# A change to a kernel

A Trainium2 kernel in raw Bass. Each change is traced through the code before it is run; then its result is given, and at the end why.

## The inputs

From the reference program:

~~~python
kernel_name = 'mk_lm_tower_d1_tok_ids1024_r4_bd1f98'
~~~

The reference program's inputs, by name, type and shape:

~~~text
x: int32 [32, 128]
L0_tok_emb0: float32 [5000, 256]
L0_tok_emb1: float32 [5000, 64]
L0_tok_emb2: float32 [40000, 16]
L0_tok_emb3: float32 [217735, 4]
L0_tok_proj0: float32 [256, 256]
L0_tok_proj1: float32 [256, 64]
L0_tok_proj2: float32 [256, 16]
L0_tok_proj3: float32 [256, 4]
L0_attn_W_kqv: float32 [256, 768]
L0_attn_b_kqv: float32 [768]
L0_attn_W_proj: float32 [256, 256]
L0_attn_b_proj: float32 [256]
L0_attn_slopes: float32 [16]
L0_ffn_gate_weight: float32 [32, 256]
L0_ffn_gate_up_proj: float32 [32, 384, 256]
L0_ffn_down_proj: float32 [32, 256, 192]
~~~

## The kernel

This version passes the check below. Parts that the changes do not touch are left out, as marked.

~~~python
import concourse.bass as bass
from concourse import mybir
from contextlib import ExitStack
def kernel_body(
    nc: bass.Bass,
    tokens: bass.AP,
    emb0: bass.AP,
    emb1: bass.AP,
    emb2: bass.AP,
    emb3: bass.AP,
    proj0: bass.AP,
    proj1: bass.AP,
    proj2: bass.AP,
    proj3: bass.AP,
    w_kqv: bass.AP,
    b_kqv: bass.AP,
    w_proj: bass.AP,
    b_proj: bass.AP,
    slopes: bass.AP,
    gate_weight: bass.AP,
    gate_up_proj: bass.AP,
    down_proj: bass.AP,
    out: bass.AP,
):
    fp32, bf16, i32 = mybir.dt.float32, mybir.dt.bfloat16, mybir.dt.int32
    ALU = mybir.AluOpType
    ACT = mybir.ActivationFunctionType
    AX = mybir.AxisListType
    P = 128
    NB, S = tokens.shape
    DM = emb0.shape[1]
    KC = DM // P
    NTOK = NB * S
    EMBS = [emb0, emb1, emb2, emb3]
    PROJS = [proj0, proj1, proj2, proj3]
    WIDTHS = [e.shape[1] for e in EMBS]
    STARTS = [sum(WIDTHS[:n]) for n in range(4)]
    FIRST_ID = [sum(e.shape[0] for e in EMBS[:n]) for n in range(4)]
    EW = sum(WIDTHS)
    ER = EW - KC * P
    H = slopes.shape[0]
    D = DM // H
    NC = 4
    HC = H // NC
    PAIRS = P // (2 * D)
    NE, F2, _ = gate_up_proj.shape
    F = F2 // 2
    F1 = F - P
    CAP = 256
    CC = CAP // P
    XW = DM + NE
    NEG = 1e30
    BIG = float(1 << 24)
    EPS = 1e-5
    QSCALE = -float(D) ** -0.5
    def head_of(c, j):
        return (j // 2) * 2 * PAIRS + 2 * c + j % 2
    xrow = nc.dram_tensor("xrow", (NTOK + CAP, XW), fp32).ap()
    counts_dram = nc.dram_tensor("counts_dram", (NB, NE, S), bf16).ap()
    ctx = ExitStack()
    with ctx:
        def sb(name, shape, dt=fp32):
            return ctx.enter_context(nc.sbuf_tensor(name, shape, dt))
        def pb(name, shape, dt=fp32):
            return ctx.enter_context(nc.psum_tensor(name, shape, dt))
        def sem(name):
            return ctx.enter_context(nc.semaphore(name))
# ... lines 68 to 76 left out
        minus_half = sb("minus_half", [P, 1])
# ... lines 78 to 101 left out
        wproj = sb("wproj", [P, KC, DM])
# ... lines 103 to 106 left out
        h_all = sb("h_all", [P, NB, DM])
        hb = sb("hb", [P, 2, DM])
        st1 = sb("st1", [P, 2, 6])
        mv1 = sb("mv1", [P, 2, 2])
        ve1 = sb("ve1", [P, 2, 1])
        rs1 = sb("rs1", [P, 2, 1])
# ... lines 113 to 122 left out
        yT = sb("yT", [P, 2, DM])
        h1 = sb("h1", [P, 2, DM])
        st2 = sb("st2", [P, 2, 6])
        mv2 = sb("mv2", [P, 2, 2])
        ve2 = sb("ve2", [P, 2, 1])
        rs2 = sb("rs2", [P, 2, 1])
        xr = sb("xr", [P, 2, XW])
# ... lines 130 to 134 left out
        ex = sb("ex", [P, 2, NE])
        mask = sb("mask", [P, 2, NE], bf16)
        seen = sb("seen", [P, 2, NE], bf16)
        exm = sb("exm", [P, 2, NE])
        esum = sb("esum", [P, 2, 1])
        rsum = sb("rsum", [P, 2, 1])
# ... lines 141 to 150 left out
        before = sb("before", [NB, 2, CAP])
# ... lines 152 to 179 left out
        yT_ps, ln1T_ps = bank[5][:, 0:DM], bank[5][:, 0:DM]
        proj_ps = bank[6][:, 0:DM]
# ... lines 182 to 207 left out
        h_copied = sem("h_copied")
        st1_done = sem("st1_done")
        mv1_done = sem("mv1_done")
        var1_ready = sem("var1_ready")
        rs1_ready = sem("rs1_ready")
        hb_ready = sem("hb_ready")
# ... lines 214 to 228 left out
        y_ready = sem("y_ready")
        yT_done = sem("yT_done")
        yT_copied = sem("yT_copied")
        proj_done = sem("proj_done")
        h1_ready = sem("h1_ready")
        st2_done = sem("st2_done")
        mv2_done = sem("mv2_done")
        var2_ready = sem("var2_ready")
        rs2_ready = sem("rs2_ready")
# ... lines 238 to 241 left out
        logit_copied = sem("logit_copied")
# ... lines 243 to 247 left out
        ex_ready = sem("ex_ready")
        exm_ready = sem("exm_ready")
        rsum_ready = sem("rsum_ready")
        row_ready = sem("row_ready")
        cnt_done = sem("cnt_done")
        cnt_copied = sem("cnt_copied")
        h1_out = [sem(f"h1_out{n}") for n in range(2)]
        row_out = [sem(f"row_out{n}") for n in range(2)]
# ... lines 256 to 286 left out
        AHEAD, BEHIND = 3, 3
        FULL_LO, FULL_HI = BEHIND + 1, NB - AHEAD - 1
        def steps(eng, step):
            for i in range(-AHEAD, FULL_LO):
                step(i, i % 2, lambda lag, i=i: 0 <= i + lag < NB)
            with eng.Fori(FULL_LO // 2, FULL_HI // 2) as t:
                for par in range(2):
                    step(2 * t + par, par, lambda lag: True)
            for i in range(FULL_HI, NB + BEHIND):
                step(i, i % 2, lambda lag, i=i: 0 <= i + lag < NB)
        def known(v):
            return isinstance(v, int)
        def wait(eng, s, v):
            if not known(v) or v > 0:
                eng.wait_ge(s, v)
        @block.sync
        def _(sp):
# ... lines 304 to 310 left out
            sp.dma_start(wkqv[:], w_kqv.rearrange("(c p) n -> p c n", p=P)).then_inc(weights_in, 16)
            sp.dma_start(wproj[:], w_proj.rearrange("(c p) n -> p c n", p=P)).then_inc(weights_in, 16)
            sp.dma_start(vbias[:], b_kqv[2 * DM:3 * DM].partition_broadcast(P)).then_inc(weights_in, 16)
            sp.dma_start(pbias[:], b_proj.partition_broadcast(P)).then_inc(weights_in, 16)
            sp.wait_ge(zeros_ready, 1)
            sp.dma_start(xrow[NTOK:NTOK + CAP, :].rearrange("(c p) w -> p c w", p=P), zeros[:]).then_inc(spare_out, 16)
            sp.dma_start(out[NTOK:NTOK + CAP, :].rearrange("(c p) w -> p c w", p=P),
                         zeros[:, :, 0:DM]).then_inc(spare_out, 16)
            def step(i, par, has):
                if has(-1):
                    b, p = i - 1, 1 - par
                    wait(sp, h1_ready, b + 1)
                    sp.dma_start(out[bass.ds(b * S, S), :], h1[:, p, :]).then_inc(h1_out[p], 16)
                if has(-2):
                    b, p = i - 2, par
                    wait(sp, row_ready, b + 1)
                    sp.dma_start(xrow[bass.ds(b * S, S), :], xr[:, p, :]).then_inc(row_out[p], 16)
                if has(-3):
                    b, p = i - 3, 1 - par
                    wait(sp, cnt_copied, b + 1)
                    sp.dma_start(counts_dram[bass.ds(b, 1), :, :].rearrange("b e s -> e (b s)"),
                                 cnt[:, p, :]).then_inc(cnt_out[p], 16)
            steps(sp, step)
# ... lines 334 to 338 left out
            def load(e, p, t):
                if not (known(e) and e < 2):
                    wait(sp, guT_done, e - 1)
                    wait(sp, dnT_done, e - 1)
                rows = gate_up_proj[bass.ds(e, 1), :, :].rearrange("e (a f) h -> f (e a) h", a=2)
                sp.dma_start(gu[:, p, 0:3:2, :], rows[0:P, :, :]).then_inc(gu_in[p], 16)
                for a in range(2):
                    sp.dma_start(gu[a * F1:(a + 1) * F1, p, 1, :], rows[P:F, a, :]).then_inc(gu_in[p], 16)
                sp.dma_start(dn[:, p, :, :], down_proj[bass.ds(e, 1), :, :].rearrange("e (c p) f -> p (e c) f", p=P)
                             ).then_inc(dn_in[p], 16)
# ... lines 349 to 356 left out
        def _(pool):
            nc.gpsimd.memset(ident[:], 0.0).then_inc(pool_step, 1)
            nc.gpsimd.memset(upper_f[:], 1.0).then_inc(pool_step, 1)
            nc.gpsimd.memset(minus_half[:], -0.5)
            nc.gpsimd.iota(rel_i[:], pattern=[[1, S]], base=0, channel_multiplier=-1)
# ... lines 362 to 364 left out
            nc.gpsimd.iota(slotp_i[:], pattern=[[P, CC]], base=0, channel_multiplier=1)
            pool.wait_ge(pool_step, 2)
            nc.gpsimd.affine_select(out=ident[:], in_=ident[:], compare_op=ALU.not_equal, fill=1.0, base=0,
                                    pattern=[[-1, P]], channel_multiplier=1)
            nc.gpsimd.affine_select(out=upper_f[:], in_=upper_f[:], compare_op=ALU.is_ge, fill=0.0, base=0,
                                    pattern=[[1, P]], channel_multiplier=-1).then_inc(pool_const, 1)
            def prepare_gather(b, p, t):
                wait(pool, embT_done, b - 1)
                wait(pool, gathered[p], 64 * t)
                nc.gpsimd.tensor_copy(idx[:, p, :], ids_all[:, bass.ds(b, 1), :].rearrange("p b n -> p (b n)")
                                      ).then_inc(idx_copied, 1)
                nc.gpsimd.memset(emb[:, p, :], 0.0).then_inc(emb_clear, 1)
                wait(pool, emb_clear, b + 1)
                wait(pool, idx_copied, b + 1)
            def gather(p):
                for n in range(4):
                    nc.gpsimd.indirect_dma_start(
                        out=emb[:, p, STARTS[n]:STARTS[n] + WIDTHS[n]], out_offset=None, in_=EMBS[n],
                        in_offset=bass.IndirectOffsetOnAxis(ap=idx[:, p, n:n + 1], axis=0),
                        bounds_check=EMBS[n].shape[0] - 1, oob_is_err=False).then_inc(gathered[p], 16)
            def step(i, par, has, t):
                if has(-1):
                    b, p = i - 1, 1 - par
                    wait(pool, var2_ready, b + 1)
                    nc.gpsimd.tensor_tensor(rs2[:, p, :], ve2[:, p, :], minus_half[:], ALU.pow).then_inc(rs2_ready, 1)
                if has(2):
                    b, p = i + 2, par
                    wait(pool, var1_ready, b + 1)
                    nc.gpsimd.tensor_tensor(rs1[:, p, :], ve1[:, p, :], minus_half[:], ALU.pow).then_inc(rs1_ready, 1)
                if has(3):
                    prepare_gather(i + 3, 1 - par, t(3))
                if has(0):
                    b, p = i, par
                    wait(pool, h1_ready, b - 1)
                    nc.gpsimd.tensor_tensor(hb[:, p, :], h_all[:, bass.ds(b, 1), :].rearrange("p b n -> p (b n)"),
                                            pbias[:], ALU.add).then_inc(hb_ready, 1)
                if has(3):
                    gather(1 - par)
            pool.wait_ge(ids_ready, 1)
            pool.wait_ge(weights_in, 64)
            for i in range(-AHEAD, FULL_LO):
                step(i, i % 2, lambda lag, i=i: 0 <= i + lag < NB, lambda lag, i=i: (i + lag) // 2)
            with pool.Fori(FULL_LO // 2, FULL_HI // 2) as t:
                for par in range(2):
                    step(2 * t + par, par, lambda lag: True, lambda lag: t + (par + lag) // 2)
            for i in range(FULL_HI, NB + BEHIND):
                step(i, i % 2, lambda lag, i=i: 0 <= i + lag < NB, lambda lag, i=i: (i + lag) // 2)
            pool.wait_ge(spare_out, 32)
            for n in range(2):
                pool.wait_ge(row_out[n], 16 * NB // 2)
                pool.wait_ge(h1_out[n], 16 * NB // 2)
            def fetch(e, p, t):
                wait(pool, rows_ready, e + 1)
                wait(pool, xg_in[p], 16 * CC * t)
                wait(pool, xgT_done, e - 1)
                wait(pool, wcol_ready, e - 1)
                nc.gpsimd.tensor_copy(gidx[:, p, :], rows_all[:, bass.ds(e, 1), :].rearrange("p e c -> p (e c)")
                                      ).then_inc(gidx_copied, 1)
                pool.wait_ge(spare_out, 32)
                wait(pool, gidx_copied, e + 1)
                for c in range(CC):
                    nc.gpsimd.indirect_dma_start(
                        out=xg[:, p, c, :], out_offset=None, in_=xrow,
                        in_offset=bass.IndirectOffsetOnAxis(ap=gidx[:, p, c:c + 1], axis=0),
                        bounds_check=NTOK + CAP - 1, oob_is_err=False).then_inc(xg_in[p], 16)
            def add(e, p, t):
                if known(e) and e == 0:
                    pass
                else:
                    wait(pool, added[1 - p], 16 * CC * (t + p))
                nc.gpsimd.tensor_copy(sidx[:, p, :], rows_all[:, bass.ds(e, 1), :].rearrange("p e c -> p (e c)")
                                      ).then_inc(sidx_copied, 1)
                pool.wait_ge(spare_out, 32)
                wait(pool, eo_ready, e + 1)
                wait(pool, sidx_copied, e + 1)
                for c in range(CC):
                    nc.gpsimd.indirect_dma_start(
                        out=out, out_offset=bass.IndirectOffsetOnAxis(ap=sidx[:, p, c:c + 1], axis=0),
                        in_=eo[:, p, c, :], in_offset=None, bounds_check=NTOK + CAP - 1, oob_is_err=True,
                        compute_op=ALU.add).then_inc(added[p], 16)
            fetch(0, 0, 0)
            fetch(1, 1, 0)
# ... lines 447 to 453 left out
        def _(act):
            def exps(i, p, c):
                wait(act, min_ready, NC * i + c + 1)
                for j in range(HC):
                    last = nc.scalar.activation(sc[:, p, c, j, :], sc[:, p, c, j, :], ACT.Exp,
                                                bias=mn[:, p, c, j:j + 1], scale=-1.0)
                last.then_inc(prob_ready, 1)
            def probT_copy(i, c):
                wait(act, probT_done, NC * i + c + 1)
                wait(act, pv_done, NC * i + c - 1)
                nc.scalar.copy(pT[:, c % 2, :, :], probT_ps[c % 2][:].rearrange("p (j s) -> p j s", j=HC)
                               ).then_inc(probT_copied, 1)
            def step(i, par, has):
                if has(2):
                    b, p = i + 2, par
                    wait(act, embT_done, b + 1)
                    nc.scalar.copy(embT[:, p, 0:KC * P], embT_ps[:, 0:KC * P])
                    nc.scalar.copy(embT[0:ER, p, KC * P:], embT_ps[0:ER, KC * P:(KC + 1) * P]).then_inc(embT_copied, 1)
                if has(0):
                    exps(i, par, 0)
                if has(-1):
                    b, p = i - 1, 1 - par
                    wait(act, yT_done, b + 1)
                    nc.scalar.copy(yT[:, p, :], yT_ps).then_inc(yT_copied, 1)
                if has(2):
                    b = i + 2
                    wait(act, h_done, b + 1)
                    nc.scalar.copy(h_all[:, bass.ds(b, 1), :].rearrange("p b n -> p (b n)"), h_ps).then_inc(h_copied, 1)
                if has(0):
                    exps(i, par, 1)
                    exps(i, par, 2)
                if has(1):
                    b, p = i + 1, 1 - par
                    wait(act, ln1T_done, b + 1)
                    nc.scalar.copy(ln1T[:, p, :], ln1T_ps).then_inc(ln1T_copied, 1)
                if has(0):
                    probT_copy(i, 0)
                    exps(i, par, 3)
                    probT_copy(i, 1)
                if has(-2):
                    b, p = i - 2, par
                    wait(act, ln2T_done, b + 1)
                    nc.scalar.copy(ln2T[:, p, :], ln2T_ps).then_inc(ln2T_copied, 1)
                if has(0):
                    probT_copy(i, 2)
                    probT_copy(i, 3)
                if has(-2):
                    b, p = i - 2, par
                    wait(act, nmax_ready, b + 1)
                    nc.scalar.activation(ex[:, p, :], logits[:, p, :], ACT.Exp, bias=nmax[:, p, :]).then_inc(ex_ready, 1)
            steps(act, step)
            def weights(e, p):
                wait(act, guT_done, e + 1)
                nc.scalar.copy(guT[:, p, 0, :], guT_ps[0][:, 0:F2])
                wait(act, dnT_done, e + 1)
                nc.scalar.copy(dnT[:, p, 0, :], dnT_ps[:, 0:DM])
                nc.scalar.copy(dnT[0:F1, p, 1, :], dnT_ps[0:F1, DM:2 * DM]).then_inc(wT_copied_act, 1)
                wait(act, xgT_done, e + 1)
                nc.scalar.copy(xgT[:, p, :, :], xgT_ps[:].rearrange("p (c s) -> p c s", c=KC)).then_inc(xgT_copied, 1)
            def silus(e):
                wait(act, gate_done, 3 * e + 2)
                wait(act, hT_ready, e)
                nc.scalar.activation(silu_a[:], gate_ps, ACT.Silu)
                nc.scalar.activation(silu_b[:], mixed_ps[0:F1, :], ACT.Silu).then_inc(silu_ready, 1)
# ... lines 518 to 526 left out
        def _(dve):
            v = nc.vector
            chain = [0]
            def link(ins):
                chain[0] += 1
                ins.then_inc(dve_step, 1)
                dve.wait_ge(dve_step, chain[0])
# ... lines 534 to 556 left out
            link(last)
            v.tensor_tensor(ids_all[:].rearrange("p b n -> p n b"), low[:], shifted[:], ALU.add).then_inc(ids_ready, 1)
            dve.wait_ge(setup_T, 2)
            v.tensor_copy(projT[:], bank[0][:].rearrange("p (c n) -> p c n", c=KC))
# ... lines 561 to 575 left out
            for c in range(NC):
                for j in range(HC):
                    last = v.tensor_tensor(bias_neg[:, c, j, :], bias_neg[:, c, j, :], rel[:], ALU.add)
            last.then_inc(setup_ready, 1)
            dve.wait_ge(setup_ready, 1)
            def scores(i, p, c):
                n = NC * i + c
                wait(dve, score_done, n + 1)
                if c == 0:
                    wait(dve, pv_done, NC * (i - 1))
                v.tensor_tensor(sc[:, p, c, :, :], score_ps[c % 2][:].rearrange("p (j s) -> p j s", j=HC),
                                bias_neg[:, c, :, :], ALU.add).then_inc(score_read, 1)
                wait(dve, score_read, n + 1)
                v.tensor_reduce(mn[:, p, c, :], sc[:, p, c, :, :], axis=AX.X, op=ALU.min).then_inc(min_ready, 1)
            def variance(st, mv, ve, b, mv_done, var_ready):
                v.bn_aggr(mv, st).then_inc(mv_done, 1)
                wait(dve, mv_done, b + 1)
                v.tensor_scalar(ve, mv[:, 1:2], EPS, None, ALU.add).then_inc(var_ready, 1)
            def step(i, par, has, t):
                if has(-1):
                    b, p = i - 1, 1 - par
                    wait(dve, pv_done, NC * (b + 1))
                    v.reciprocal(rden[:, p, :], y_ps[:, :, D:D + 1].rearrange("p h o -> p (h o)")).then_inc(rden_ready, 1)
                    wait(dve, rden_ready, b + 1)
                    wait(dve, yT_done, b - 1)
                    v.tensor_tensor(y[:, p, :].rearrange("p (h d) -> p h d", h=H), y_ps[:, :, 0:D],
                                    rden[:, p, :].unsqueeze(2).to_broadcast([P, H, D]), ALU.mult).then_inc(y_ready, 1)
                if has(0):
                    scores(i, par, 0)
                    scores(i, par, 1)
                    scores(i, par, 2)
                if has(2):
                    b, p = i + 2, par
                    wait(dve, h_copied, b + 1)
                    v.bn_stats(st1[:, p, :], h_all[:, bass.ds(b, 1), :].rearrange("p b n -> p (b n)")).then_inc(st1_done, 1)
                    wait(dve, st1_done, b + 1)
                if has(0):
                    scores(i, par, 3)
                if has(2):
                    variance(st1[:, p, :], mv1[:, p, :], ve1[:, p, :], b, mv1_done, var1_ready)
                if has(-1):
                    b, p = i - 1, 1 - par
                    wait(dve, proj_done, b + 1)
                    wait(dve, hb_ready, b + 1)
                    wait(dve, h1_out[p], 16 * t(-1))
                    v.tensor_tensor(h1[:, p, :], proj_ps, hb[:, p, :], ALU.add).then_inc(h1_ready, 1)
                    wait(dve, h1_ready, b + 1)
                    v.bn_stats(st2[:, p, :], h1[:, p, :]).then_inc(st2_done, 1)
                    wait(dve, st2_done, b + 1)
                if has(1):
                    b, p = i + 1, 1 - par
                    wait(dve, qk_done, b + 1)
                    wait(dve, score_done, NC * (b - 1))
                    v.tensor_tensor(qT[:, p, :, :], q_ps, qbias[:].unsqueeze(2).to_broadcast([P, KC, S]), ALU.add)
                    v.scalar_tensor_tensor(kT[:, p, :, 0, :], k_ps, even[:],
                                           kbias_even[:].unsqueeze(2).to_broadcast([P, KC, S]), ALU.mult, ALU.add)
                    v.scalar_tensor_tensor(kT[:, p, :, 1, :], k_ps, odd[:],
                                           kbias_odd[:].unsqueeze(2).to_broadcast([P, KC, S]), ALU.mult, ALU.add
                                           ).then_inc(qk_ready, 1)
                if has(-1):
                    b, p = i - 1, 1 - par
                    variance(st2[:, p, :], mv2[:, p, :], ve2[:, p, :], b, mv2_done, var2_ready)
                if has(1):
                    b, p = i + 1, 1 - par
                    wait(dve, v_done, b + 1)
                    wait(dve, pv_done, NC * (b - 1))
                    v.tensor_tensor(vv[:, p, :, 0:D], v_ps.rearrange("p (h d) -> p h d", h=H),
                                    vbias[:].rearrange("p (h d) -> p h d", h=H), ALU.add).then_inc(v_ready, 1)
                if has(2):
                    b, p = i + 2, par
                    wait(dve, rs1_ready, b + 1)
                    wait(dve, ln1T_done, b - 1)
                    v.tensor_scalar(ln1[:, p, :], h_all[:, bass.ds(b, 1), :].rearrange("p b n -> p (b n)"),
                                    mv1[:, p, 0:1], rs1[:, p, :], ALU.subtract, ALU.mult).then_inc(ln1_ready, 1)
                if has(-1):
                    b, p = i - 1, 1 - par
                    wait(dve, rs2_ready, b + 1)
                    wait(dve, row_out[p], 16 * t(-1))
                    v.tensor_scalar(xr[:, p, 0:DM], h1[:, p, :], mv2[:, p, 0:1], rs2[:, p, :],
                                    ALU.subtract, ALU.mult).then_inc(ln2_ready, 1)
                if has(-2):
                    b, p = i - 2, par
                    wait(dve, logit_done, b + 1)
                    v.tensor_copy(logits[:, p, :], logit_ps).then_inc(logit_copied, 1)
                    wait(dve, logit_copied, b + 1)
                if has(-3):
                    b, p = i - 3, 1 - par
                    wait(dve, cnt_done, b + 1)
                    wait(dve, cnt_out[p], 16 * t(-3))
                    v.tensor_scalar(cnt[:, p, :], cnt_ps, float(CAP), None, ALU.min).then_inc(cnt_copied, 1)
                if has(-2):
                    b, p = i - 2, par
                    v.max(top8[:, p, :], logits[:, p, :]).then_inc(top8_ready, 1)
                    wait(dve, top8_ready, b + 1)
                    v.tensor_scalar(nmax[:, p, :], top8[:, p, 0:1], -1.0, None, ALU.mult).then_inc(nmax_ready, 1)
                    v.match_replace(rest[:, p, :], top8[:, p, :], logits[:, p, :], -3e38).then_inc(rest_ready, 1)
                    wait(dve, rest_ready, b + 1)
                    wait(dve, cnt_done, b - 1)
                    v.tensor_tensor(mask[:, p, :], logits[:, p, :], rest[:, p, :], ALU.not_equal).then_inc(mask_ready, 1)
                    wait(dve, mask_ready, b + 1)
                    wait(dve, seen_ready, b)
                    wait(dve, cnt_done, b)
                    v.tensor_tensor(seen[:, p, :], seen[:, 1 - p, :], mask[:, p, :], ALU.add).then_inc(seen_ready, 1)
                    wait(dve, ex_ready, b + 1)
                    v.scalar_tensor_tensor(exm[:, p, :], ex[:, p, :], 1.0, mask[:, p, :], ALU.mult, ALU.mult,
                                           accum_out=esum[:, p, :]).then_inc(exm_ready, 1)
                    wait(dve, exm_ready, b + 1)
                    v.reciprocal(rsum[:, p, :], esum[:, p, :]).then_inc(rsum_ready, 1)
                    wait(dve, rsum_ready, b + 1)
                    v.tensor_scalar(xr[:, p, DM:XW], exm[:, p, :], rsum[:, p, :], None, ALU.mult).then_inc(row_ready, 1)
            for i in range(-AHEAD, FULL_LO):
                step(i, i % 2, lambda lag, i=i: 0 <= i + lag < NB, lambda lag, i=i: (i + lag) // 2)
            with dve.Fori(FULL_LO // 2, FULL_HI // 2) as t:
                for par in range(2):
                    step(2 * t + par, par, lambda lag: True, lambda lag: t + (par + lag) // 2)
            for i in range(FULL_HI, NB + BEHIND):
                step(i, i % 2, lambda lag, i=i: 0 <= i + lag < NB, lambda lag, i=i: (i + lag) // 2)
            dve.wait_ge(cum_in, 32)
            def spread(e, p):
                wait(dve, onehot_ready, e - 1)
                v.tensor_scalar(before[:, p, :], slot_row[:], cum_p[:, bass.ds(e, 1), S - 1:S].rearrange("b e s -> b (e s)"),
                                None, ALU.is_lt).then_inc(before_ready, 1)
                wait(dve, before_ready, e + 1)
                wait(dve, rows_done, e - 1)
                v.scalar_tensor_tensor(onehot[:, p, :], slot_row[:],
                                       cum[:, bass.ds(e, 1), S - 1:S].rearrange("b e s -> b (e s)"),
                                       before[:, p, :], ALU.is_lt, ALU.subtract).then_inc(onehot_ready, 1)
            cumrow_ps = eo_ps[:, 0:CC * S].rearrange("p (c s) -> p c s", c=CC)
            base_ps = eo_ps[:, CC * S:CC * S + 2 * CC].rearrange("p (c k) -> p c k", c=CC)
            def number(e, p):
                wait(dve, rows_done, e + 1)
                for c in range(CC):
                    v.tensor_scalar(le[:, p, c, :], cumrow_ps[:, c, :], slotp[:, c:c + 1], None, ALU.is_le, ALU.add,
                                    accum_out=nle[:, p, c:c + 1])
                v.tensor_tensor(t_a[:, p, :], base_ps[:, :, 1], spare[:], ALU.mult).then_inc(row_a, 1)
                wait(dve, row_a, e + 1)
                v.tensor_tensor(t_b[:, p, :], spare[:], t_a[:, p, :], ALU.subtract).then_inc(row_b, 1)
                v.tensor_tensor(t_c[:, p, :], base_ps[:, :, 0], nle[:, p, :], ALU.add).then_inc(row_c, 1)
                wait(dve, row_b, e + 1)
                wait(dve, row_c, e + 1)
                v.tensor_tensor(rows_all[:, bass.ds(e, 1), :].rearrange("p e c -> p (e c)"), t_b[:, p, :], t_c[:, p, :],
                                ALU.add).then_inc(rows_ready, 1)
            def weights(e, p):
                wait(dve, guT_done, e + 1)
                v.tensor_copy(guT[:, p, 1, :], guT_ps[1][:, 0:F2]).then_inc(wT_copied_dve, 1)
            def take_weights(e, p, t):
                wait(dve, xg_in[p], 16 * CC * (t + 1))
                wait(dve, eo_ready, e - 1)
                v.tensor_copy(wcol[:, p, :], xg[:, p, :, bass.ds(e + DM, 1)].rearrange("p c o -> p (c o)")
                              ).then_inc(wcol_ready, 1)
            def gates(e):
                wait(dve, silu_ready, e + 1)
                wait(dve, gate_done, 3 * e + 3)
                wait(dve, eo_done, e)
                v.tensor_tensor(hT_a[:], silu_a[:], up_ps, ALU.mult)
                v.tensor_tensor(hT_b[:], silu_b[:], mixed_ps[F1:P, :], ALU.mult).then_inc(hT_ready, 1)
            def weigh(e, p, t):
                wait(dve, eo_done, e + 1)
                wait(dve, wcol_ready, e + 1)
                wait(dve, added[p], 16 * CC * t)
                for c in range(CC):
                    last = v.tensor_scalar(eo[:, p, c, :], eo_ps[:, c * DM:(c + 1) * DM], wcol[:, p, c:c + 1], None,
                                           ALU.mult)
                last.then_inc(eo_ready, 1)
# ... lines 740 to 745 left out
            def expert(e, p, t, ids, more):
                if ids:
                    spread(e + 2, p)
                gates(e)
                if ids:
                    number(e + 2, p)
                if more:
                    weights(e + 1, 1 - p)
                    take_weights(e + 1, 1 - p, t + p)
                weigh(e, p, t)
# ... lines 756 to 761 left out
        def _(pe):
# ... lines 763 to 775 left out
            def transposed(dst, src, done):
                for c in range(KC):
                    last = tr(dst[:, c * P:(c + 1) * P], src[:, c * P:(c + 1) * P], ident[:])
                last.then_inc(done, 1)
            def score(i, p, c):
                n = NC * i + c
                if c == 0:
                    wait(pe, qk_ready, i + 1)
                wait(pe, score_read, n - 1)
                if c == 1:
                    wait(pe, v_ready, i + 1)
                rows = slice(2 * D * c, 2 * D * (c + 1))
                for r in range(KC):
                    last = mm(score_ps[c % 2][:, r * 2 * S:(r + 1) * 2 * S], qT[rows, p, r, :],
                              kT[rows, p, r, :, :].rearrange("p a s -> p (a s)"), start=True, stop=True)
                last.then_inc(score_done, 1)
            def probT(i, p, c):
                n = NC * i + c
                wait(pe, prob_ready, n + 1)
                wait(pe, probT_copied, n - 1)
                for j in range(HC):
                    last = tr(probT_ps[c % 2][:, j * S:(j + 1) * S], sc[:, p, c, j, :], ident[:])
                last.then_inc(probT_done, 1)
            def pv(i, p, c):
                if c == 0:
                    wait(pe, v_ready, i + 1)
                    wait(pe, y_ready, i)
                wait(pe, probT_copied, NC * i + c + 1)
                for j in range(HC):
                    n = head_of(c, j)
                    last = mm(y_ps[:, n, :], pT[:, c % 2, j, :], vv[:, p, n, :], start=True, stop=True)
                last.then_inc(pv_done, 1)
            def step(i, par, has, t):
                if has(0):
                    score(i, par, 0)
                if has(2):
                    b, p = i + 2, par
                    wait(pe, gathered[p], 64 * (t(2) + 1))
                    wait(pe, ln2T_copied, b - 4)
                    for c in range(KC):
                        tr(embT_ps[:, c * P:(c + 1) * P], emb[:, p, c * P:(c + 1) * P], ident[:])
                    tr(embT_ps[0:ER, KC * P:(KC + 1) * P], emb[:, p, KC * P:EW], ident[:]).then_inc(embT_done, 1)
                if has(0):
                    score(i, par, 1)
                if has(-1):
                    b, p = i - 1, 1 - par
                    wait(pe, y_ready, b + 1)
                    transposed(yT_ps, y[:, p, :], yT_done)
                if has(0):
                    score(i, par, 2)
                if has(2):
                    b, p = i + 2, par
                    wait(pe, embT_copied, b + 1)
                    wait(pe, h_copied, b)
                    for c in range(KC):
                        mm(h_ps, embT[:, p, c * P:(c + 1) * P], projT[:, c, :], start=(c == 0), stop=False)
                    mm(h_ps, embT[0:ER, p, KC * P:(KC + 1) * P], projT_r[:], start=False, stop=True).then_inc(h_done, 1)
                if has(0):
                    score(i, par, 3)
                if has(-1):
                    b, p = i - 1, 1 - par
                    wait(pe, yT_copied, b + 1)
                    wait(pe, h1_ready, b)
                    wait(pe, logit_copied, b - 1)
                    wait(pe, cnt_copied, b - 2)
                    for c in range(KC):
                        last = mm(proj_ps, yT[:, p, c * P:(c + 1) * P], wproj[:, c, :], start=(c == 0), stop=(c == KC - 1))
                    last.then_inc(proj_done, 1)
                if has(1):
                    b, p = i + 1, 1 - par
                    wait(pe, ln1_ready, b + 1)
                    transposed(ln1T_ps, ln1[:, p, :], ln1T_done)
                if has(0):
                    probT(i, par, 0)
                if has(1):
                    b, p = i + 1, 1 - par
                    wait(pe, ln1T_copied, b + 1)
                    wait(pe, score_read, NC * b - 1)
                    for n, w, off in ((0, wq, 0), (1, wkqv, 0)):
                        for r in range(KC):
                            o = (n * KC + r) * S
                            for c in range(KC):
                                last = mm(bank[0][:, o:o + S], w[:, c, off + r * P:off + (r + 1) * P],
                                          ln1T[:, p, c * P:(c + 1) * P], start=(c == 0), stop=(c == KC - 1))
                    last.then_inc(qk_done, 1)
                if has(0):
                    probT(i, par, 1)
                    pv(i, par, 0)
                if has(1):
                    b, p = i + 1, 1 - par
                    wait(pe, score_read, NC * b)
                    for c in range(KC):
                        last = mm(v_ps, ln1T[:, p, c * P:(c + 1) * P], wkqv[:, c, 2 * DM:3 * DM],
                                  start=(c == 0), stop=(c == KC - 1))
                    last.then_inc(v_done, 1)
                if has(0):
                    probT(i, par, 2)
                    pv(i, par, 1)
                if has(-2):
                    b, p = i - 2, par
                    wait(pe, ln2_ready, b + 1)
                    wait(pe, h_copied, NB if known(b) and b + 5 > NB else b + 5)
                    transposed(ln2T_ps, xr[:, p, 0:DM], ln2T_done)
                if has(0):
                    probT(i, par, 3)
                    pv(i, par, 2)
                if has(-3):
                    b, p = i - 3, 1 - par
                    wait(pe, seen_ready, b + 1)
                    wait(pe, cnt_copied, b)
                    wait(pe, logit_copied, b + 1)
                    wait(pe, h1_ready, min(b + 3, NB) if known(b) else b + 3)
                    mm(cnt_ps, mask[:, p, :], upper[:], start=True, stop=False)
                    mm(cnt_ps, seen[:, 1 - p, :], ones[:], start=False, stop=True).then_inc(cnt_done, 1)
                if has(-2):
                    b, p = i - 2, par
                    wait(pe, ln2T_copied, b + 1)
                    wait(pe, logit_copied, b)
                    wait(pe, cnt_copied, b - 1)
                    wait(pe, h1_ready, min(b + 2, NB) if known(b) else b + 2)
                    for c in range(KC):
                        last = mm(logit_ps, ln2T[:, p, c * P:(c + 1) * P], gateT[:, c, :], start=(c == 0), stop=(c == KC - 1))
                    last.then_inc(logit_done, 1)
                if has(0):
                    pv(i, par, 3)
            for i in range(-AHEAD, FULL_LO):
                step(i, i % 2, lambda lag, i=i: 0 <= i + lag < NB, lambda lag, i=i: (i + lag) // 2)
            with pe.Fori(FULL_LO // 2, FULL_HI // 2) as t:
                for par in range(2):
                    step(2 * t + par, par, lambda lag: True, lambda lag: t + (par + lag) // 2)
            for i in range(FULL_HI, NB + BEHIND):
                step(i, i % 2, lambda lag, i=i: 0 <= i + lag < NB, lambda lag, i=i: (i + lag) // 2)
            pe.wait_ge(cnt_copied, NB)
            pe.wait_ge(cum_in, 32)
            def rows(e, p):
                wait(pe, onehot_ready, e + 1)
                wait(pe, rows_ready, e)
                wait(pe, eo_ready, e - 2)
                for c in range(CC):
                    mm(eo_ps[:, c * S:(c + 1) * S], onehot[:, p, c * P:(c + 1) * P],
                       cum[:, bass.ds(e, 1), :].rearrange("b e s -> b (e s)"), start=True, stop=True)
                for c in range(CC):
                    o = CC * S + 2 * c
                    last = mm(eo_ps[:, o:o + 2], onehot[:, p, c * P:(c + 1) * P], seq_col[:], start=True, stop=True)
                last.then_inc(rows_done, 1)
# ... lines 921 to 933 left out
            def tokensT(e, p, t):
                wait(pe, xg_in[p], 16 * CC * (t + 1))
                for k in range(KC):
                    for c in range(CC):
                        last = tr(xgT_ps[:, k * CAP + c * P:k * CAP + (c + 1) * P], xg[:, p, c, k * P:(k + 1) * P], ident[:])
                last.then_inc(xgT_done, 1)
            def gate_up(e, p):
                wait(pe, wT_copied_act, e + 1)
                wait(pe, wT_copied_dve, e + 1)
                wait(pe, xgT_copied, e + 1)
                for m, dst in enumerate((gate_ps, mixed_ps, up_ps)):
                    for k in range(KC):
                        last = mm(dst, guT[:, p, k, m * P:(m + 1) * P], xgT[:, p, k, :], start=(k == 0), stop=(k == KC - 1))
                    last.then_inc(gate_done, 1)
            def down(e, p):
                wait(pe, hT_ready, e + 1)
                wait(pe, eo_ready, e)
                wait(pe, rows_ready, min(e + 3, NE) if known(e) else e + 3)
                for c in range(CC):
                    cs = slice(c * P, (c + 1) * P)
                    o = eo_ps[:, c * DM:(c + 1) * DM]
                    mm(o, hT_a[:, cs], dnT[:, p, 0, :], start=True, stop=False)
                    last = mm(o, hT_b[:, cs], dnT[0:F1, p, 1, :], start=False, stop=True)
                last.then_inc(eo_done, 1)
# ... lines 958 to 961 left out
            def expert(e, p, t, ids, more):
                gate_up(e, p)
                if ids:
                    rows(e + 2, p)
                if more:
                    weightsT(e + 1, 1 - p, t + p)
                    tokensT(e + 1, 1 - p, t + p)
                down(e, p)
# ... lines 970 to 974 left out
_INS = ['x', 'L0_tok_emb0', 'L0_tok_emb1', 'L0_tok_emb2', 'L0_tok_emb3', 'L0_tok_proj0', 'L0_tok_proj1', 'L0_tok_proj2',
        'L0_tok_proj3', 'L0_attn_W_kqv', 'L0_attn_b_kqv', 'L0_attn_W_proj', 'L0_attn_b_proj', 'L0_attn_slopes',
        'L0_ffn_gate_weight', 'L0_ffn_gate_up_proj', 'L0_ffn_down_proj']
_SPARE = 256
def kernel(**inputs):
# ... lines 980 to 985 left out
    for name in _INS:
        a = _np.ascontiguousarray(inputs[name])
        arrays[f"in_{name}_dram"] = a
        args.append(nc.dram_tensor(f"in_{name}_dram", a.shape, _mybir.dt.from_np(a.dtype), kind="ExternalInput").ap())
    nb, s = inputs['x'].shape
    dm = inputs['L0_tok_emb0'].shape[1]
    args.append(nc.dram_tensor("out_0_dram", (nb * s + _SPARE, dm), _mybir.dt.float32, kind="ExternalOutput").ap())
# ... lines 993 to 996 left out
~~~

## The check

Each version is built for the chip and then run in the instruction-level simulator with its race detector on. The run must end, and the outputs must be finite and agree with the reference within bounds. A version can fail by a data race, a semaphore race, a deadlock, NaN or inf, wrong values, a read of memory that it has not written, or a refusal by the build. The simulator fills memory that was never written with NaN and refuses most reads of bytes that still belong to an earlier tile. The race detector takes semaphore waits and drains, with what follows from them, as order. Queue order serves between TensorE's matmuls and transposes, except in the row-tile case below; on another engine it does not order a compute instruction's write after an earlier compute instruction's read, whatever the distance. It also counts as data races, when nothing orders them, two engines on one PSUM bank and 32-partition quadrant, reads included; two matmuls from different row tiles of one tiling mode into one bank and quadrant; and two Pool instructions in which different Q7 cores both read or both write the same 16 partitions, the cores being counted from each operand's start partition. A wait on an engine's compute instruction covers its earlier compute instructions. Most reads of SBUF or PSUM bytes last written under another tensor's name are refused, padding included.

## Change 1, to the kernel above

~~~diff
--- before.py
+++ after.py
@@ -317,14 +317,14 @@
             sp.dma_start(out[NTOK:NTOK + CAP, :].rearrange("(c p) w -> p c w", p=P),
                          zeros[:, :, 0:DM]).then_inc(spare_out, 16)
             def step(i, par, has):
+                if has(-3):
+                    b, p = i - 3, 1 - par
+                    wait(sp, row_ready, b + 1)
+                    sp.dma_start(xrow[bass.ds(b * S, S), :], xr[:, p, :]).then_inc(row_out[p], 16)
                 if has(-1):
                     b, p = i - 1, 1 - par
                     wait(sp, h1_ready, b + 1)
                     sp.dma_start(out[bass.ds(b * S, S), :], h1[:, p, :]).then_inc(h1_out[p], 16)
-                if has(-2):
-                    b, p = i - 2, par
-                    wait(sp, row_ready, b + 1)
-                    sp.dma_start(xrow[bass.ds(b * S, S), :], xr[:, p, :]).then_inc(row_out[p], 16)
                 if has(-3):
                     b, p = i - 3, 1 - par
                     wait(sp, cnt_copied, b + 1)
@@ -383,23 +383,24 @@
                         in_offset=bass.IndirectOffsetOnAxis(ap=idx[:, p, n:n + 1], axis=0),
                         bounds_check=EMBS[n].shape[0] - 1, oob_is_err=False).then_inc(gathered[p], 16)
             def step(i, par, has, t):
-                if has(-1):
-                    b, p = i - 1, 1 - par
-                    wait(pool, var2_ready, b + 1)
-                    nc.gpsimd.tensor_tensor(rs2[:, p, :], ve2[:, p, :], minus_half[:], ALU.pow).then_inc(rs2_ready, 1)
-                if has(2):
-                    b, p = i + 2, par
-                    wait(pool, var1_ready, b + 1)
-                    nc.gpsimd.tensor_tensor(rs1[:, p, :], ve1[:, p, :], minus_half[:], ALU.pow).then_inc(rs1_ready, 1)
                 if has(3):
                     prepare_gather(i + 3, 1 - par, t(3))
                 if has(0):
                     b, p = i, par
+                    wait(pool, h_copied, b + 1)
                     wait(pool, h1_ready, b - 1)
                     nc.gpsimd.tensor_tensor(hb[:, p, :], h_all[:, bass.ds(b, 1), :].rearrange("p b n -> p (b n)"),
                                             pbias[:], ALU.add).then_inc(hb_ready, 1)
                 if has(3):
                     gather(1 - par)
+                if has(2):
+                    b, p = i + 2, par
+                    wait(pool, var1_ready, b + 1)
+                    nc.gpsimd.tensor_tensor(rs1[:, p, :], ve1[:, p, :], minus_half[:], ALU.pow).then_inc(rs1_ready, 1)
+                if has(-1):
+                    b, p = i - 1, 1 - par
+                    wait(pool, var2_ready, b + 1)
+                    nc.gpsimd.tensor_tensor(rs2[:, p, :], ve2[:, p, :], minus_half[:], ALU.pow).then_inc(rs2_ready, 1)
             pool.wait_ge(ids_ready, 1)
             pool.wait_ge(weights_in, 64)
             for i in range(-AHEAD, FULL_LO):
@@ -471,16 +472,12 @@
                     nc.scalar.copy(embT[0:ER, p, KC * P:], embT_ps[0:ER, KC * P:(KC + 1) * P]).then_inc(embT_copied, 1)
                 if has(0):
                     exps(i, par, 0)
-                if has(-1):
-                    b, p = i - 1, 1 - par
-                    wait(act, yT_done, b + 1)
-                    nc.scalar.copy(yT[:, p, :], yT_ps).then_inc(yT_copied, 1)
+                    exps(i, par, 1)
                 if has(2):
                     b = i + 2
                     wait(act, h_done, b + 1)
                     nc.scalar.copy(h_all[:, bass.ds(b, 1), :].rearrange("p b n -> p (b n)"), h_ps).then_inc(h_copied, 1)
                 if has(0):
-                    exps(i, par, 1)
                     exps(i, par, 2)
                 if has(1):
                     b, p = i + 1, 1 - par
@@ -489,13 +486,18 @@
                 if has(0):
                     probT_copy(i, 0)
                     exps(i, par, 3)
+                if has(-1):
+                    b, p = i - 1, 1 - par
+                    wait(act, yT_done, b + 1)
+                    nc.scalar.copy(yT[:, p, :], yT_ps).then_inc(yT_copied, 1)
+                if has(0):
                     probT_copy(i, 1)
+                    probT_copy(i, 2)
                 if has(-2):
                     b, p = i - 2, par
                     wait(act, ln2T_done, b + 1)
                     nc.scalar.copy(ln2T[:, p, :], ln2T_ps).then_inc(ln2T_copied, 1)
                 if has(0):
-                    probT_copy(i, 2)
                     probT_copy(i, 3)
                 if has(-2):
                     b, p = i - 2, par
@@ -592,6 +594,25 @@
                 wait(dve, mv_done, b + 1)
                 v.tensor_scalar(ve, mv[:, 1:2], EPS, None, ALU.add).then_inc(var_ready, 1)
             def step(i, par, has, t):
+                if has(0):
+                    scores(i, par, 0)
+                if has(-3):
+                    b, p = i - 3, 1 - par
+                    wait(dve, ex_ready, b + 1)
+                    v.scalar_tensor_tensor(exm[:, p, :], ex[:, p, :], 1.0, mask[:, p, :], ALU.mult, ALU.mult,
+                                           accum_out=esum[:, p, :]).then_inc(exm_ready, 1)
+                    wait(dve, exm_ready, b + 1)
+                    v.reciprocal(rsum[:, p, :], esum[:, p, :]).then_inc(rsum_ready, 1)
+                    wait(dve, rsum_ready, b + 1)
+                    v.tensor_scalar(xr[:, p, DM:XW], exm[:, p, :], rsum[:, p, :], None, ALU.mult).then_inc(row_ready, 1)
+                if has(0):
+                    scores(i, par, 1)
+                    scores(i, par, 2)
+                if has(2):
+                    b, p = i + 2, par
+                    wait(dve, h_copied, b + 1)
+                    v.bn_stats(st1[:, p, :], h_all[:, bass.ds(b, 1), :].rearrange("p b n -> p (b n)")).then_inc(st1_done, 1)
+                    wait(dve, st1_done, b + 1)
                 if has(-1):
                     b, p = i - 1, 1 - par
                     wait(dve, pv_done, NC * (b + 1))
@@ -601,27 +622,9 @@
                     v.tensor_tensor(y[:, p, :].rearrange("p (h d) -> p h d", h=H), y_ps[:, :, 0:D],
                                     rden[:, p, :].unsqueeze(2).to_broadcast([P, H, D]), ALU.mult).then_inc(y_ready, 1)
                 if has(0):
-                    scores(i, par, 0)
-                    scores(i, par, 1)
-                    scores(i, par, 2)
-                if has(2):
-                    b, p = i + 2, par
-                    wait(dve, h_copied, b + 1)
-                    v.bn_stats(st1[:, p, :], h_all[:, bass.ds(b, 1), :].rearrange("p b n -> p (b n)")).then_inc(st1_done, 1)
-                    wait(dve, st1_done, b + 1)
-                if has(0):
                     scores(i, par, 3)
                 if has(2):
                     variance(st1[:, p, :], mv1[:, p, :], ve1[:, p, :], b, mv1_done, var1_ready)
-                if has(-1):
-                    b, p = i - 1, 1 - par
-                    wait(dve, proj_done, b + 1)
-                    wait(dve, hb_ready, b + 1)
-                    wait(dve, h1_out[p], 16 * t(-1))
-                    v.tensor_tensor(h1[:, p, :], proj_ps, hb[:, p, :], ALU.add).then_inc(h1_ready, 1)
-                    wait(dve, h1_ready, b + 1)
-                    v.bn_stats(st2[:, p, :], h1[:, p, :]).then_inc(st2_done, 1)
-                    wait(dve, st2_done, b + 1)
                 if has(1):
                     b, p = i + 1, 1 - par
                     wait(dve, qk_done, b + 1)
@@ -634,7 +637,12 @@
                                            ).then_inc(qk_ready, 1)
                 if has(-1):
                     b, p = i - 1, 1 - par
-                    variance(st2[:, p, :], mv2[:, p, :], ve2[:, p, :], b, mv2_done, var2_ready)
+                    wait(dve, proj_done, b + 1)
+                    wait(dve, hb_ready, b + 1)
+                    wait(dve, h1_out[p], 16 * t(-1))
+                    v.tensor_tensor(h1[:, p, :], proj_ps, hb[:, p, :], ALU.add).then_inc(h1_ready, 1)
+                    wait(dve, h1_ready, b + 1)
+                    v.bn_stats(st2[:, p, :], h1[:, p, :]).then_inc(st2_done, 1)
                 if has(1):
                     b, p = i + 1, 1 - par
                     wait(dve, v_done, b + 1)
@@ -647,6 +655,9 @@
                     wait(dve, ln1T_done, b - 1)
                     v.tensor_scalar(ln1[:, p, :], h_all[:, bass.ds(b, 1), :].rearrange("p b n -> p (b n)"),
                                     mv1[:, p, 0:1], rs1[:, p, :], ALU.subtract, ALU.mult).then_inc(ln1_ready, 1)
+                if has(-1):
+                    b, p = i - 1, 1 - par
+                    variance(st2[:, p, :], mv2[:, p, :], ve2[:, p, :], b, mv2_done, var2_ready)
                 if has(-1):
                     b, p = i - 1, 1 - par
                     wait(dve, rs2_ready, b + 1)
@@ -676,13 +687,6 @@
                     wait(dve, seen_ready, b)
                     wait(dve, cnt_done, b)
                     v.tensor_tensor(seen[:, p, :], seen[:, 1 - p, :], mask[:, p, :], ALU.add).then_inc(seen_ready, 1)
-                    wait(dve, ex_ready, b + 1)
-                    v.scalar_tensor_tensor(exm[:, p, :], ex[:, p, :], 1.0, mask[:, p, :], ALU.mult, ALU.mult,
-                                           accum_out=esum[:, p, :]).then_inc(exm_ready, 1)
-                    wait(dve, exm_ready, b + 1)
-                    v.reciprocal(rsum[:, p, :], esum[:, p, :]).then_inc(rsum_ready, 1)
-                    wait(dve, rsum_ready, b + 1)
-                    v.tensor_scalar(xr[:, p, DM:XW], exm[:, p, :], rsum[:, p, :], None, ALU.mult).then_inc(row_ready, 1)
             for i in range(-AHEAD, FULL_LO):
                 step(i, i % 2, lambda lag, i=i: 0 <= i + lag < NB, lambda lag, i=i: (i + lag) // 2)
             with dve.Fori(FULL_LO // 2, FULL_HI // 2) as t:
@@ -811,6 +815,7 @@
                 if has(2):
                     b, p = i + 2, par
                     wait(pe, gathered[p], 64 * (t(2) + 1))
+                    wait(pe, h_copied, b)
                     wait(pe, ln2T_copied, b - 4)
                     for c in range(KC):
                         tr(embT_ps[:, c * P:(c + 1) * P], emb[:, p, c * P:(c + 1) * P], ident[:])
@@ -818,32 +823,23 @@
                 if has(0):
                     score(i, par, 1)
                 if has(-1):
-                    b, p = i - 1, 1 - par
-                    wait(pe, y_ready, b + 1)
-                    transposed(yT_ps, y[:, p, :], yT_done)
+                    pv(i - 1, 1 - par, 2)
                 if has(0):
                     score(i, par, 2)
                 if has(2):
                     b, p = i + 2, par
                     wait(pe, embT_copied, b + 1)
-                    wait(pe, h_copied, b)
                     for c in range(KC):
                         mm(h_ps, embT[:, p, c * P:(c + 1) * P], projT[:, c, :], start=(c == 0), stop=False)
                     mm(h_ps, embT[0:ER, p, KC * P:(KC + 1) * P], projT_r[:], start=False, stop=True).then_inc(h_done, 1)
+                if has(-1):
+                    pv(i - 1, 1 - par, 3)
                 if has(0):
                     score(i, par, 3)
-                if has(-1):
-                    b, p = i - 1, 1 - par
-                    wait(pe, yT_copied, b + 1)
-                    wait(pe, h1_ready, b)
-                    wait(pe, logit_copied, b - 1)
-                    wait(pe, cnt_copied, b - 2)
-                    for c in range(KC):
-                        last = mm(proj_ps, yT[:, p, c * P:(c + 1) * P], wproj[:, c, :], start=(c == 0), stop=(c == KC - 1))
-                    last.then_inc(proj_done, 1)
                 if has(1):
                     b, p = i + 1, 1 - par
                     wait(pe, ln1_ready, b + 1)
+                    wait(pe, yT_copied, b - 2)
                     transposed(ln1T_ps, ln1[:, p, :], ln1T_done)
                 if has(0):
                     probT(i, par, 0)
@@ -858,8 +854,22 @@
                                 last = mm(bank[0][:, o:o + S], w[:, c, off + r * P:off + (r + 1) * P],
                                           ln1T[:, p, c * P:(c + 1) * P], start=(c == 0), stop=(c == KC - 1))
                     last.then_inc(qk_done, 1)
+                if has(-1):
+                    b, p = i - 1, 1 - par
+                    wait(pe, y_ready, b + 1)
+                    transposed(yT_ps, y[:, p, :], yT_done)
                 if has(0):
                     probT(i, par, 1)
+                if has(-1):
+                    b, p = i - 1, 1 - par
+                    wait(pe, yT_copied, b + 1)
+                    wait(pe, h1_ready, b)
+                    wait(pe, logit_copied, b - 1)
+                    wait(pe, cnt_copied, b - 2)
+                    for c in range(KC):
+                        last = mm(proj_ps, yT[:, p, c * P:(c + 1) * P], wproj[:, c, :], start=(c == 0), stop=(c == KC - 1))
+                    last.then_inc(proj_done, 1)
+                if has(0):
                     pv(i, par, 0)
                 if has(1):
                     b, p = i + 1, 1 - par
@@ -878,7 +888,6 @@
                     transposed(ln2T_ps, xr[:, p, 0:DM], ln2T_done)
                 if has(0):
                     probT(i, par, 3)
-                    pv(i, par, 2)
                 if has(-3):
                     b, p = i - 3, 1 - par
                     wait(pe, seen_ready, b + 1)
@@ -896,8 +905,6 @@
                     for c in range(KC):
                         last = mm(logit_ps, ln2T[:, p, c * P:(c + 1) * P], gateT[:, c, :], start=(c == 0), stop=(c == KC - 1))
                     last.then_inc(logit_done, 1)
-                if has(0):
-                    pv(i, par, 3)
             for i in range(-AHEAD, FULL_LO):
                 step(i, i % 2, lambda lag, i=i: 0 <= i + lag < NB, lambda lag, i=i: (i + lag) // 2)
             with pe.Fori(FULL_LO // 2, FULL_HI // 2) as t:
~~~

### Trace

1. The hunks, in order.
 - SP: the `xrow` store moves from lag -2 to lag -3 and to the front of the step (`xr`, `row_ready`, `row_out`).
 - Pool: `prepare_gather`, `hb` and `gather` now come before `rs1`, and `rs1` before `rs2`; a wait `h_copied, b + 1` is added before `hb`.
 - ACT: `exps(i, par, 1)` precedes the `h_all` copy. The `yT` copy moves behind `exps(i, par, 3)`. `probT_copy(i, 2)` moves before the `ln2T` copy.
 - DVE top: `scores(0)` first, then the `exm`/`rsum`/`xr[DM:XW]` block at lag -3, and the `y` block moves behind `st1`.
 - DVE middle: the `h1` and `st2` block moves behind the qk evacuation, and the trailing wait on `st2_done` goes away.
 - DVE later: `variance(st2 ...)` moves behind `ln1`; the old `exm` tail is removed.
 - PE: `h_copied, b` now precedes the embedding transposes. `pv(·,2)` and `pv(·,3)` slip to the next step. `yT` and `proj` move later. `yT_copied, b - 2` is added before `ln1T` (bank 5).

2. SP. Step i waits `row_ready` for i-2 rows, produced near the front of DVE step i. It then stores `h1` of i-1 and `cnt` of i-3. DVE waits `row_out[p], 16 * t(-1)` before `ln2` of i-1, which needs row i-3 of the same parity stored. At i = 6 this is row 3, whose row_ready comes from the lag -3 block at the front of DVE step 6. No cycle follows. The last row, NB-1, goes out at i = NB+2, inside `range(FULL_HI, NB + BEHIND)`.

3. Pool. `hb` of i reads `h_all` of i, which ACT writes in step i-2. Formerly the `var1_ready` wait implied that copy. Now `wait(pool, h_copied, b + 1)` states it. `rs1` of i+2 needs `var1_ready`, and `rs2` of i-1 needs `var2_ready`. DVE now issues the first variance before the second, and waits `rs1_ready` before the second, so the Pool order matches. Here `rs2` placed first would block, and it is placed last.

4. Bank 5, shared by `yT_ps` and `ln1T_ps`. In PE step 6, `ln1T` of 7 waits `yT_copied` 5, so the copy of yT 4 is done. `yT` of 5 comes after the qk matmuls, which wait `ln1T_copied, b + 1` with b = 7. ACT has then read the bank. Both reuses are closed.

5. Bank 6. `proj` of 5 in step 6 waits `logit_copied` 4 and `cnt_copied` 3, the last users from step 5. The later `cnt` and `logit` matmuls wait `h1_ready` 6, meaning h1 of 5 was read out of `proj_ps`. Closed by those three waits.

6. Attention, step i = 6. `pv(5,2)` needs `probT_copied` 23, issued by ACT in step 5. `probT_copy(5,3)` needs `pv_done` 22, that is pv(5,0) and pv(5,1), both in PE step 5. `pv(5,3)` gives `pv_done` 24. DVE's `y` of 5 waits 24 after scores(6,2); PE reaches pv(5,3) with `score_read` 25 satisfied by scores(6,0). `vv[1]` is rewritten for 7 only after `pv_done` 24, so the late pv reads are safe. `pv(6,0)` waits `y_ready` 6 before writing `y_ps`. Can the delayed yT block PE? yT of 5 needs `y_ready` 6, which needs pv(5,3), already issued. `proj` needs the ACT copy behind exps(6,3), which needs scores(6,3), already served by PE. The circle stays open.

7. Score banks as the waits show them: qk of 7 writes `bank[0]` after `score_read` 27, and `v` of 7 waits `score_read` 28. The next scores wait `qk_ready` and `v_ready`. The moved DVE blocks do not weaken these waits.

8. Embedding path. Transposes of i+2 wait `h_copied` i+2, a copy from ACT step i-1, and `ln2T_copied` i-2, also earlier. The `h` matmuls wait `embT_copied`, so dropping the wait there loses nothing. The partly omitted bank assignments for these names are not needed to see that each former wait still exists and earlier.

9. Delayed `exm`. In step 6 it reads `ex` and `mask` of 3. `wait(dve, ex_ready, b + 1)` closes the producer, which ACT issues in step 5 from the nmax of step 5. `logits` and `nmax` of slot p are reused two steps later, with an `ex_ready` wait for the same b between. `ex` is reused by ACT only after a later `nmax_ready`, which covers the exm read. Each of `exm`, `esum` and `rsum` is still waited for before its read.

10. The removed wait. Old code ended the h1 block with `wait(dve, st2_done, b + 1)`, before `variance`. New code has `v.bn_stats(st2[:, p, :], h1[:, p, :]).then_inc(st2_done, 1)` and then the next block. Does `variance` wait on st2 itself? Its first line is `v.bn_aggr(mv, st).then_inc(mv_done, 1)`, and its only wait, on `mv_done`, comes afterwards. So the semaphore is raised and not awaited in these lines.

11. Could something between imply it? Middle step i = 6: `bn_stats` of 5, then waits `v_done` 8 and `pv_done` 24, the `vv` write, waits `rs1_ready` 9 and `ln1T_done` 7, the `ln1` write, then `bn_aggr`. PE's path to v of 7 takes `h1_ready` 5 and `y_ready` 6, all from DVE instructions before this `bn_stats`; `score_read` 28 is earlier too. Pool's path to rs1 of 8 takes `var1_ready` 9 and `h1_ready` 5, also earlier. None of them follows the completion of `bn_stats` of 5.

12. Tail check, i = NB. `has(1)` and `has(2)` are false and `has(-1)` is true, so `bn_stats` of NB-1 is followed directly by `bn_aggr` of the same `st2[:, 1 - par, :]` bytes, with no instruction and no wait between. The first trip with `has(-1)`, i = 1, has the intervening blocks but no covering wait, as in step 11. The Trainium skill's VectorE page says that the DRAIN between two Vector instructions does not make a same-engine read after write safe, and that stale reads were measured without a semaphore. One intervening op was measured to help in the middle trips, but the adjacent tail pair has none, and the check counts only waits and drains with what follows from them.

13. The st1 twin keeps `wait(dve, st1_done, b + 1)` before its variance, so only st2 is exposed. Step 11 finds the pair unordered on every schedule, from i = 1 on. Waits elsewhere are satisfiable, so no hang should precede it. The forecast is a data race in SBUF on `st2`, DVE write against DVE read; wrong values would be a possible consequence only.

Verdict before the run: it fails with a data race (chance of passing: 4 in 100).

### Result

The version failed with a data race.

~~~text
RaceCondition: Single-core race (core 0)
READ(mv1) without proper synchronization with prior op WRITE(mv1) which is DVE instruction #108, but this READ is only synchronized with DVE instructions through #106.
Prior Instruction I-1435 : DVE BNStatsAggregate out=[dt.float32@mv1_set:[[4, 128], [1, 2]]] in=[dt.float32@st1_set:[[12, 128], [1, 6]]]  update:S[mv1_done]++1
Current Instruction I-1437 : DVE TensorScalarPtr wait:S[mv1_done]>=1 out=[dt.float32@ve1_set:[[2, 128], [1, 1]]] in=[dt.float32@mv1_set+1:[[4, 128], [1, 1]], 0.00001] op0=AluOpType.add reverse0=False op1=AluOpType.bypass reverse1=False apply_transpose=False is_tensor_scalar_addr=False is_scalar_tensor_tensor=False is_tensor_tensor_scan=False negate_second_output=False  update:S[var1_ready]++1
~~~

## Trying a fix

The message names `mv1`: `TensorScalarPtr` I-1437 waits only for `mv1_done` >= 1 after aggregate I-1435. Block 0's aggregate already supplied that count. The change put the `y` block, with `b, p = i - 1, 1 - par`, between `bn_stats` of `st1` and `variance(st1[:, p, :], ...)`, which sets no `b, p` of its own. At i = 1 it gets b = 0, p = 0 instead of 3 and 1: slot 0, as the missing offset shows, and a wait for 1 where the fourth aggregate needs 4. The repair must set b and p again at the call; moving `y` back would undo the reorder. Steps 10 to 12 also stand: `bn_aggr` of `st2` needs its `st2_done` wait, restored at its variance call. No other printed block of a step inherits a wrong pair.

~~~diff
--- before.py
+++ after.py
@@ -625,4 +625,5 @@
                     scores(i, par, 3)
                 if has(2):
+                    b, p = i + 2, par
                     variance(st1[:, p, :], mv1[:, p, :], ve1[:, p, :], b, mv1_done, var1_ready)
                 if has(1):
@@ -658,4 +659,5 @@
                 if has(-1):
                     b, p = i - 1, 1 - par
+                    wait(dve, st2_done, b + 1)
                     variance(st2[:, p, :], mv2[:, p, :], ve2[:, p, :], b, mv2_done, var2_ready)
                 if has(-1):
~~~

At i = 1 the `st1` variance now uses slot 1 and waits for `mv1_done` 4, the count its own aggregate supplies. The `st2_done` wait for b + 1 follows the matching `bn_stats` on DVE, so it can be met and orders the read. No tensor or semaphore is added. The delayed `exm`, `pv` and `yT` blocks trace without a cycle or uncovered reuse; the risk left is one that the early stop hid, likely in left-out bank assignments. Chance of passing: 88 in 100.

The patched version passed the check.

The run confirms that rebinding `b, p` and waiting for `st2_done` together satisfy the check; neither hunk was tested alone, and the patched version was not run on a chip. The first cures the wrong slot and count, the second the missing order. Every moved block keeps its new place. The `st2_done` wait could also stand right after `bn_stats`, where it stood before the change.

## Why change 1 failed

The rule, from code and message: a same-engine read on DVE needs a wait whose count its producer must have supplied, or other waits or drains from which that order follows. Before the change only `scores(i, par, 3)` stood between, which does not touch `b` or `p`; for `st2` the wait itself gave order.

The Trainium skill's VectorE page says the DRAIN does not make a same-engine read after write safe, so the low count leaves the read unordered on a chip too. At i = 1 that alone changes no value, since slot 0 is aggregated a second time from block 2's unchanged `st1`. A chip would be harmed through the slot, whatever the order: slot 1 is not aggregated, which leaves block 1's `mv1` for `ln1` of block 3 (not run).

The trace in hindsight. The outcome was reached by a wrong cause: the trace blamed `st2`, while the message names `mv1`. Step 13 is false: "so only st2 is exposed"; from i = 1 the `st1` variance waits for i instead of i + 3. Steps 10 to 12 found a genuine missing wait, which the patched version restores, but it comes later in the step than the reported pair; no run shows it alone. No step followed `b` and `p` through the moved block.

To carry over. When blocks that rebind shared Python names such as `b, p` are reordered, recompute those names at every later use that relied on an earlier binding, with numbers for the first trip on which the inserted block is active. Check both the wait count and the buffer slot.
